# A change to a kernel

A Trainium2 kernel in raw Bass. Each change is traced through the code before it is run; then its result is given, and at the end why.

## The inputs

From the reference program:

~~~python
kernel_name = 'mk_gps_d2_gnn_r16_e1eab3'
~~~

The reference program's inputs, by name, type and shape:

~~~text
x: float32 [3125, 256]
src: int32 [50000]
dst: int32 [50000]
edge_weight: float32 [50000]
L0_gnn_W1: float32 [256, 256]
L0_gnn_b1: float32 [256]
L0_gnn_W2: float32 [256, 256]
L0_gnn_b2: float32 [256]
L0_mix_w_qkv: float32 [768, 256, 5]
L0_mix_bn_gamma: float32 [768]
L0_mix_bn_beta: float32 [768]
L0_mix_w_dw: float32 [768, 1, 5]
L0_mix_w_pw: float32 [768, 32, 1]
L0_mix_w_res: float32 [256, 512, 1]
L0_mix_b_res: float32 [256]
L0_ffn_Wr: float32 [256, 8]
L0_ffn_br: float32 [8]
L0_ffn_W1: float32 [8, 256, 512]
L0_ffn_b1: float32 [8, 512]
L0_ffn_W2: float32 [8, 512, 256]
L0_ffn_b2: float32 [8, 256]
L0_ffn_gamma: float32 [256]
L0_ffn_beta: float32 [256]
L1_gnn_W1: float32 [256, 1024]
L1_gnn_b1: float32 [1024]
L1_gnn_W2: float32 [1024, 256]
L1_gnn_b2: float32 [256]
L1_mix_kln_weight: float32 [8, 1, 32]
L1_mix_kln_bias: float32 [8, 1, 32]
L1_mix_vln_weight: float32 [8, 1, 32]
L1_mix_vln_bias: float32 [8, 1, 32]
L1_ffn_gate_w: float32 [256, 16]
L1_ffn_gate_b: float32 [16]
L1_ffn_w1: float32 [16, 256, 512]
L1_ffn_b1: float32 [16, 512]
L1_ffn_w2: float32 [16, 512, 256]
L1_ffn_b2: float32 [16, 256]
L1_ffn_gamma: float32 [256]
L1_ffn_beta: float32 [256]
~~~

## The kernel

This version passes the check below. Parts that the changes do not touch are left out, as marked.

~~~python
import math
from contextlib import ExitStack
import numpy as np
import concourse.bass as bass
from concourse import mybir
F32 = mybir.dt.float32
I32 = mybir.dt.int32
U32 = mybir.dt.uint32
BF16 = mybir.dt.bfloat16
ALU = mybir.AluOpType
ACT = mybir.ActivationFunctionType
AX = mybir.AxisListType
ds = bass.ds
P = 128
N = 3125
D = 256
KD = D // P
E = 50000
U = 5
T = -(-N // P)
NP = T * P
NI = T // U
TAIL = N - (T - 1) * P
assert T % U == 0
C = 4
GE = C * P
B = 4
G = -(-E // (GE * B)) * B
GB = G // B
W = 96
MAXR = -(-N // W)
NA = NP + P
BIG = 16384.0
CH = U * P
HALF = CH // 2
NCH = NP // CH
TD = 3 * D
KQ = TD // P
# ... lines 39 to 41 left out
TOPK = 2
TILES1 = (TOPK * N + E1 * (P - 1)) // P
PAIRS = -(-TILES1 // 2)
SLOTS = 2 * PAIRS * P
HC = 32
HEADS = D // HC
CAPACITY = float(math.ceil(N * 1.25 / E0))
NORMS = ("l0", "f0", "f0z", "l1", "f1", "f1z")
MAXNORM = float(np.float32(1.0 - 1e-5))
ATANH_MAX = math.atanh(MAXNORM)
TINY = 1e-30
class Asked:
    def __init__(self, engine, asked, answered):
        self.engine, self.asked, self.answered, self.n = engine, asked, answered, 0
    def ask(self, instruction):
        self.n += 1
        instruction.then_inc(self.asked, 1)
        self.engine.wait_ge(self.answered, self.n)
    def take(self):
        self.n += 1
        self.engine.wait_ge(self.asked, self.n)
    def give(self, instruction):
        instruction.then_inc(self.answered, 1)
class Chain:
    def __init__(self, engine, semaphore):
        self.engine, self.semaphore = engine, semaphore
        self.before, self.n, self.base = 0, 0, None
    def __call__(self, instruction):
        instruction.then_inc(self.semaphore, 1)
        self.n += 1
        at = self.before + self.n
        self.engine.wait_ge(self.semaphore, at if self.base is None else self.base + at)
    def enter(self, i, per):
        self.before, self.n, self.per, self.base = self.before + self.n, 0, per, i * per
    def leave(self, times):
        assert self.n == self.per, (self.n, self.per)
        self.before, self.n, self.base = self.before + self.per * times, 0, None
def kernel_body(nc, A, out):
    with ExitStack() as ctx:
        def sb(name, shape, dt=F32):
            return ctx.enter_context(nc.sbuf_tensor(name, shape, dt))
        semaphores = {}
        def S(name):
            if name not in semaphores:
                semaphores[name] = ctx.enter_context(nc.semaphore(name))
            return semaphores[name]
        X = sb("X", [P, T, D])
        big = sb("big", [P, KD * NP + (KD + 1) * NA])
        XNT = big[:, 0:KD * NP].rearrange("p (k n) -> p k n", k=KD)
        ACC = big[:, KD * NP:KD * NP + (KD + 1) * NA].rearrange("p (k n) -> p k n", k=KD + 1)
        MB = sb("MB", [P, T, D])
        ident = sb("ident", [P, P])
        iota = sb("iota", [P, W])
        ones = sb("ones", [P, P])
        zeros = sb("zeros", [P, P])
        ones16 = sb("ones16", [P, P], BF16)
        blockones = sb("blockones", [P, P])
        before = sb("before", [P, P])
        pcol = sb("pcol", [P, 2])
        tables = sb("tables", [P, 4, (G + 1) * C])
        def table(k):
            return tables[:, k, :].rearrange("p (g c) -> p g c", c=C)
        idx = table(0).bitcast(I32)
# ... lines 105 to 108 left out
        base = sb("base", [1, G], I32)
        rounds = sb("rounds", [1, 1], I32)
        farthest = sb("farthest", [1, 1])
        idxs = sb("idxs", [P, U, C], I32)
        st = sb("st", [P, T, 6])
        mv = sb("mv", [P, T, 2])
        rs = sb("rs", [P, T])
        nm = sb("nm", [P, T])
        sc = sb("sc", [P, 8, T])
        valid = sb("valid", [P, T])
        dinvc = sb("dinvc", [P, T])
        NWORK = 20640
        work = sb("work", [P, NWORK])
        PS = ctx.enter_context(nc.psum_tensor("PS", [P, 8, 512], F32))
        xn_dram = nc.dram_tensor("xn_table", (NP, D), F32).ap()
        xe_dram = nc.dram_tensor("expert_rows", (SLOTS + TOPK * P, D), F32).ap()
        xs_dram = nc.dram_tensor("xs_table", (NP, D), F32).ap()
        def areas(*sizes, start=0):
            at, found = start, []
            for n in sizes:
                found.append(work[:, at:at + n])
                at += n
            assert at <= NWORK, at
            return found
        def v3(ap, b):
            return ap.rearrange("p (a b) -> p a b", b=b)
# ... lines 135 to 138 left out
        GATHER = B * C * D + 3 * C * W
        xb = v3(gflat[:, 0:U * D], D)
# ... lines 141 to 168 left out
        gb0 = v3(gb0_, D)
        wr = v3(f0r_[:, 0:KD * E0], E0)
        r0 = v3(f0r_[:, KD * E0:KD * E0 + 10 * E0], E0)
        ysum = f0r_[:, 120:122]
# ... lines 173 to 193 left out
        NTILE = 2 * PAIRS
# ... lines 195 to 211 left out
        gb1 = v3(gb1_, D)
        block = ctx.enter_context(nc.Block())
        def stage_end(eng, k):
            eng.drain().then_inc(S("stages"), 1)
            eng.wait_ge(S("stages"), 5 * k)
        def col(ap, t):
            return ap[:, ds(t, 1)]
        def tile_of(ap, t):
            return ap[:, ds(t, 1), :].rearrange("p a b -> p (a b)")
        def row(ap):
            return ap.rearrange("(a n) -> a n", a=1)
        full_groups, last_group = E // GE, E % GE
        def tiles_stats(src, i):
            for u in range(U):
                ins = nc.vector.bn_stats(tile_of(st, i * U + u), tile_of(src, i * U + u))
            return ins
        def ln_stats(v, ch, root, eps):
            for t in range(T):
                ins = nc.vector.bn_aggr(mv[:, t, :], st[:, t, :])
            ch(ins)
            root.ask(nc.vector.tensor_scalar(rs[:, :], mv[:, :, 1], eps, None, ALU.add))
            ch(nc.vector.reciprocal(rs[:, :], rs[:, :]))
            ch(nc.vector.scalar_tensor_tensor(out=nm[:, :], in0=mv[:, :, 0], scalar=-1.0, in1=rs[:, :],
                                              op0=ALU.mult, op1=ALU.mult))
        def root_of(fn, ap, scale=1.0):
            fn.take()
            fn.give(nc.scalar.activation(ap, ap, ACT.Sqrt, scale=scale))
        def ln_tiles_dve(v, s, scaled=None, extra=None):
            with v.Fori(0, NI) as i:
                for u in range(U):
                    t = i * U + u
                    v.wait_ge(S(s + "_tp"), t + 1)
                    nc.vector.tensor_scalar(xb[:, u, :], tile_of(X, t), col(rs, t), col(nm, t),
                                            ALU.mult, ALU.add).then_inc(S(s + "_xb"), 1)
                    if scaled is not None:
                        v.wait_ge(S(s + "_xb"), t + 1)
                        nc.vector.tensor_scalar(hb[:, u, :], xb[:, u, :], col(scaled, t), None,
                                                ALU.mult).then_inc(S(s + "_hb"), 1)
                if extra is not None:
                    for u in range(U):
                        extra(i, u, i * U + u)
        def ln_tiles_pe(pe, s, scaled=False, after=None):
            nc.tensor.sem_inc(S(s + "_tp"), U)
            with pe.Fori(0, NI) as i:
                for u in range(U):
                    t = i * U + u
                    pe.wait_ge(S(s + "_xb"), t + 1)
                    pe.wait_ge(S(s + "_free"), t + 1)
                    for k in range(KD):
                        ins = nc.tensor.transpose(PS[:, u, k * P:(k + 1) * P], xb[:, u, k * P:(k + 1) * P], ident[:, :])
                    if scaled:
                        pe.wait_ge(S(s + "_hb"), t + 1)
                        for k in range(KD):
                            ins = nc.tensor.transpose(PS[:, u, D + k * P:D + (k + 1) * P],
                                                      hb[:, u, k * P:(k + 1) * P], ident[:, :])
                        for m in range(KD):
                            nc.tensor.matmul(PS[:, 5 + m, 0:D], hb[:, u, m * P:(m + 1) * P], hb[:, u, :],
                                             start=False, stop=False, skip_group_check=True)
                            ins = nc.tensor.matmul(PS[:, 7, m:m + 1], hb[:, u, m * P:(m + 1) * P], ones[:, 0:1],
                                                   start=False, stop=False, skip_group_check=True)
                    ins.then_inc(S(s + "_tp"), 1)
                if after is not None:
                    for u in range(U):
                        after(i, u, i * U + u)
        def ln_tiles_act(act, s, table=None, scaled=False, free=None):
            nc.scalar.sem_inc(S(s + "_free"), U)
            if table is None:
                act.wait_ge(S("norms"), NORMS.index(s) + 1)
            with act.Fori(0, NI) as i:
                for u in range(U):
                    t = i * U + u
                    a, b = (rs, nm) if table is None else table
                    nc.scalar.activation(tile_of(MB, t), tile_of(X, t), ACT.Identity, bias=col(b, t),
                                         scale=col(a, t)).then_inc(S(s + "_mb"), 1)
                for u in range(U):
                    t = i * U + u
                    act.wait_ge(S(s + "_tp"), t + 1 + U)
                    ins = nc.scalar.activation(XNT[:, :, ds(t * P, P)], v3(PS[:, u, 0:D], P), ACT.Copy)
                    if scaled:
                        ins = nc.scalar.activation(H0T[:, :, ds(t * P, P)], v3(PS[:, u, D:2 * D], P), ACT.Copy)
                    ins.then_inc(S(s + "_free"), 1)
        def table_store(sp, s, dram):
            with sp.Fori(0, NI) as i:
                sp.wait_ge(S(s + "_mb"), i * U + U)
                sp.dma_start(dram.rearrange("(t p) d -> p t d", p=P)[:, ds(i * U, U), :],
                             MB[:, ds(i * U, U), :]).then_inc(S(s + "_table"), 16)
            sp.wait_ge(S(s + "_table"), 16 * NI)
        def gather_pool(pool, s, dram, r, b):
            for q in range(B):
                n = r * G + b * B + q
                nxt = (q + 1) % B
                pool.wait_ge(S(f"{s}_rows{nxt}"), (r * GB + b + (q + 1) // B) * (16 * C))
                nc.gpsimd.tensor_copy(idxs[:, nxt, :], tile_of(idx, b * B + q + 1)).then_inc(S(s + "_idxs"), 1)
                pool.wait_ge(S(s + "_sum"), n + 1)
                pool.wait_ge(S(s + "_idxs"), n + r + 1)
                nc.gpsimd.sem_inc(S("idxs_seen"), 1)
# ... lines 308 to 312 left out
        def first_indices(pool, s, r):
            if not isinstance(r, int):
                pool.wait_ge(S(s + "_idxs"), r * (G + 1))
                pool.sem_inc(S("idxs_seen"), 1)
            nc.gpsimd.tensor_copy(idxs[:, 0, :], tile_of(idx, 0)).then_inc(S(s + "_idxs"), 1)
        def gather_pe(pe, s, r, b, q, degrees):
            n = r * G + b * B + q
# ... lines 320 to 332 left out
        def windows(s, g, h, weighted):
            for j in range(C):
                at = rel[:, ds(g, 1), j:j + 1].rearrange("p a c -> p (a c)")
                wt_j = ewt[:, ds(g, 1), j:j + 1].rearrange("p a c -> p (a c)")
                if weighted:
                    nc.vector.tensor_scalar(oh16[:, h, j, :], iota[:, :], at, None, ALU.is_equal)
                    ins = nc.vector.tensor_scalar(oh[:, h, j, :], iota[:, :], at, wt_j, ALU.is_equal, ALU.mult)
                else:
                    ins = nc.vector.tensor_scalar(oh[:, h, j, :], iota[:, :], at, None, ALU.is_equal)
            ins.then_inc(S(s + "_oh"), 1)
        def gather_dve(v, s, r, b, q, weighted, step=None):
            g = b * B + q
            planes = KD + 1 if weighted else KD
            windows(s, g + 1, (q + 1) % 2, weighted)
            if step:
                step(b, q)
            v.wait_ge(S(s + "_sum"), r * G + g + 1 + B)
            start = v.value_load(base[0:1, ds(g, 1)], min_val=0, max_val=N)
            into = ACC[:, 0:planes, ds(start, W)]
            nc.vector.tensor_tensor(into, into, v3(PS[:, 5 + q % 2, 0:planes * W], W), ALU.add)\
                .then_inc(S(s + "_added"), 1)
            v.wait_ge(S(s + "_added"), r * G + g + 1 + 2)
        def next_round(v, s, r):
            nc.vector.tensor_scalar(rel[:, 0:G, :], rel[:, 0:G, :], -float(W), None, ALU.add)\
                .then_inc(S(s + "_round"), 1)
            nc.vector.tensor_scalar(base[:, :], base[:, :], float(W), float(N), ALU.add, ALU.min)\
                .then_inc(S(s + "_round"), 1)
            v.wait_ge(S(s + "_round"), r * 2 + 2)
        def gather_pool_all(pool, s, dram):
            first_indices(pool, s, 0)
            with pool.Fori(0, GB) as b:
                gather_pool(pool, s, dram, 0, b)
            more = pool.value_load(rounds[0:1, 0:1], min_val=1, max_val=MAXR)
            with pool.If(more > 1):
                with pool.Fori(1, more) as r:
                    first_indices(pool, s, r)
                    with pool.Fori(0, GB) as b:
                        gather_pool(pool, s, dram, r, b)
        def gather_pe_all(pe, s, degrees, step):
            nc.tensor.sem_inc(S(s + "_sum"), B)
            with pe.Fori(0, GB) as b:
                for q in range(B):
                    gather_pe(pe, s, 0, b, q, degrees)
                    step(b, q)
            more = pe.value_load(rounds[0:1, 0:1], min_val=1, max_val=MAXR)
            with pe.If(more > 1):
                with pe.Fori(1, more) as r:
                    with pe.Fori(0, GB) as b:
                        for q in range(B):
                            gather_pe(pe, s, r, b, q, degrees)
# ... lines 383 to 397 left out
        def slot(u):
            return PS[:, u % 4, 0:D]
        def slot_free(t, u):
            return t + 1 + {0: 4, 4: 1}.get(u, 0)
        def bank(u):
            return PS[:, u, 0:D]
        def up_pe(pe, s, c, weights, rhs, at0, units):
            for m, w in enumerate(weights):
                for h in range(2):
                    n = m * 2 + h
                    pe.wait_ge(S(s + "_upfree"), at0 + n + 1)
                    for k in range(KD):
                        ins = nc.tensor.matmul(PS[:, 4 + n % 4, 0:HALF], w[k], rhs(k, c * CH + h * HALF),
                                               start=k == 0, stop=k == KD - 1)
                    ins.then_inc(S(s + "_up"), 1)
        def up_act(act, s, c, units, at0, func, bias, into):
            for m in range(units // 2):
                for h in range(2):
                    n = m * 2 + h
                    act.wait_ge(S(s + "_up"), at0 + n + 1)
                    nc.scalar.activation(into(m)[:, h * HALF:(h + 1) * HALF], PS[:, 4 + n % 4, 0:HALF], func,
                                         bias=bias(m)).then_inc(S(s + "_upfree"), 1)
        def epilogue_act(act, s):
            act.wait_ge(S("norms"), NORMS.index(s) + 1)
            with act.Fori(0, NI) as i:
                for u in range(U):
                    t = i * U + u
                    nc.scalar.activation(tile_of(MB, t), tile_of(MB, t), ACT.Identity, bias=col(nm, t),
                                         scale=col(rs, t)).then_inc(S("mbn"), 1)
        def epilogue_dve(v, ch, s, gb, last):
            with v.Fori(0, NI) as i:
                ch.enter(i, 3)
                v.wait_ge(S("mbn"), i * U + U + (T if last else 0))
                mb = MB[:, ds(i * U, U), :]
                xx = X[:, ds(i * U, U), :]
                ch(nc.vector.tensor_tensor(mb, mb, gb[:, 0:1, :].to_broadcast((P, U, D)), ALU.mult))
                if last:
                    ch(nc.vector.tensor_tensor(mb, mb, gb[:, 1:2, :].to_broadcast((P, U, D)), ALU.add))
                ch(nc.vector.tensor_tensor(xx, xx, mb, ALU.add))
                if last:
                    v.sem_inc(S("x_final"), 1)
                else:
                    ch(tiles_stats(X, i))
            ch.leave(NI)
        @block.sync
        def _(sp):
            def load(dst, src, name):
                sp.dma_start(dst, src).then_inc(S(name), 16)
# ... lines 446 to 529 left out
        def _(pool):
# ... lines 531 to 546 left out
            pool.wait_ge(S("consts"), 6)
            nc.gpsimd.memset(ones[:, :], 1.0).then_inc(S("consts"), 1)
            nc.gpsimd.memset(zeros[:, :], 0.0).then_inc(S("consts"), 1)
            nc.gpsimd.memset(ones16[:, :], 1.0).then_inc(S("consts"), 1)
            nc.gpsimd.iota(iota[:, :], pattern=[[1, W]], base=0, channel_multiplier=0,
# ... lines 552 to 556 left out
            nc.gpsimd.affine_select(out=before[:, :], in_=before[:, :], compare_op=ALU.is_ge, fill=0.0,
                                    base=-1, pattern=[[1, P]], channel_multiplier=-1).then_inc(S("consts"), 1)
            nc.gpsimd.memset(rel[:, :, :], -1.0).then_inc(S("consts"), 1)
            nc.gpsimd.memset(ewt[:, :, :], 0.0).then_inc(S("consts"), 1)
            nc.gpsimd.memset(idx[:, G, :], 0).then_inc(S("consts"), 1)
            nc.gpsimd.memset(ACC[:, :, :], 0.0).then_inc(S("consts"), 1)
            nc.gpsimd.memset(H0T[:, :, NP:NP + P], 0.0).then_inc(S("consts"), 1)
            stage_end(pool, 1)
            stage_end(pool, 2)
            gather_pool_all(pool, "g0", xn_dram)
            stage_end(pool, 3)
            stage_end(pool, 4)
            nc.gpsimd.memset(ACC[:, 0:KD, :], 0.0)
            pool.wait_ge(S("w_f0n"), 32)
            pool.wait_ge(S("f0_free"), T + U)
            pool.wait_ge(S("f0_xb"), T)
            with pool.Fori(0, NI) as i:
                xx = X[:, ds(i * U, U), :]
                nc.gpsimd.tensor_tensor(xx, xx, gb0[:, 1:2, :].to_broadcast((P, U, D)), ALU.add)\
                    .then_inc(S("x_beta"), 1)
            stage_end(pool, 5)
            stage_end(pool, 6)
            gather_pool_all(pool, "g1", xs_dram)
            stage_end(pool, 7)
            stage_end(pool, 8)
            stage_end(pool, 9)
            pool.wait_ge(S("f1_slots"), 1)
            pool.wait_ge(S("slots_zero"), 16 * KD)
            for t in range(T):
                if t >= U:
                    pool.wait_ge(S(f"f1_rows{t % U}"), t // U * 16 * TOPK)
                for k in range(TOPK):
                    nc.gpsimd.indirect_dma_start(
                        out=xe_dram, out_offset=bass.IndirectOffsetOnAxis(ap=slots[:, k, t:t + 1], axis=0),
                        in_=MB[:, t, :], in_offset=None).then_inc(S(f"f1_rows{t % U}"), 16)
            for u in range(U):
                pool.wait_ge(S(f"f1_rows{u}"), NI * 16 * TOPK)
            nc.gpsimd.sem_inc(S("f1_scattered"), 1)
            nc.gpsimd.sem_inc(S("f1_ys_free"), 2)
# ... lines 596 to 598 left out
                    pool.sem_inc(S("idxs_seen"), 1)
# ... lines 600 to 613 left out
                    pool.sem_inc(S("idxs_seen"), 1)
# ... lines 615 to 620 left out
        def _(act):
# ... lines 622 to 628 left out
            ln_tiles_act(act, "l0", scaled=True)
# ... lines 630 to 633 left out
            def mixer_relu(t):
                act.wait_ge(S("mix_conv"), t + 1)
                act.wait_ge(S("mix_hh"), t + 1)
                for j in range(KQ):
                    nc.scalar.activation(hh[:, 2 + j, :], PS[:, j // 4, (j % 4) * P:(j % 4 + 1) * P], ACT.Relu,
                                         bias=bnt[:, j:j + 1], scale=bns[:, j:j + 1]).then_inc(S("mix_h"), 1)
                act.wait_ge(S("mix_h"), t * KQ + KQ)
                nc.scalar.activation(hsq, hh[:, 2:8, :], ACT.Square)
# ... lines 642 to 656 left out
                act.sem_inc(S("act_seen"), 1)
# ... lines 658 to 674 left out
            with act.Fori(0, NI) as i:
# ... lines 676 to 680 left out
                for u in range(U):
                    t = i * U + u
                    act.wait_ge(S("n0_y"), t + 1)
                    nc.scalar.activation(hb[:, u, :], tile_of(MB, t), ACT.Square,
                                         accum_out=col(sc[:, 1, :], t)).then_inc(S("n0_ss"), 1)
            root_of(fn, sc[:, 1, :])
            stage_end(act, 4)
            root_of(fn, rs[:, :])
            ln_tiles_act(act, "f0")
# ... lines 690 to 692 left out
                fn.give(nc.scalar.activation(r0[0:1, 2, 0:n], r0[0:1, 1, 0:n], ACT.Exp))
            nc.scalar.sem_inc(S("f0_upfree"), 4)
            act.wait_ge(S("w_f0"), 16 * 8)
            with act.Fori(0, NCH) as c:
                act.wait_ge(S("f0_dn"), c * U + U)
                for e in range(TOPK):
                    up_act(act, "f0", c, 8, c * 16 + 8 * e, ACT.Gelu,
                           lambda m: f0b1_[:, 4 * e + m:4 * e + m + 1], lambda m: f0h[:, e, m, :])
            root_of(fn, rs[:, :])
            epilogue_act(act, "f0z")
            stage_end(act, 5)
            root_of(fn, dinvc[:, :])
            root_of(fn, rs[:, :])
            act.wait_ge(S("norms"), NORMS.index("l1") + 1)
            ln_tiles_act(act, "l1", table=(sc[:, 0, :], sc[:, 1, :]))
            stage_end(act, 6)
            for c in range(-(-T // 4)):
# ... lines 710 to 727 left out
            ln_tiles_act(act, "f1")
# ... lines 729 to 732 left out
            def copy_xt(n, k):
                act.wait_ge(S("f1_tx"), n + 1 + 2)
                nc.scalar.activation(xt[:, k, :, :], v3(PS[:, k, 0:D], P), ACT.Copy).then_inc(S("f1_xt"), 1)
# ... lines 736 to 745 left out
                for k in range(2):
                    copy_xt(i * 2 + 2 + k, k)
            stage_end(act, 10)
            root_of(fn, rs[:, :])
            epilogue_act(act, "f1z")
        @block.tensor
        def _(pe):
            pe.wait_ge(S("consts"), 18)
# ... lines 754 to 759 left out
            nc.tensor.transpose(PS[0:1, 3, 0:G], gb2[:, 0:1], ident[0:G, 0:G])
            nc.tensor.transpose(PS[0:1, 3, P:P + G], gb2[:, 1:2], ident[0:G, 0:G]).then_inc(S("tab_t"), 1)
            stage_end(pe, 1)
            for m in range(KD):
# ... lines 764 to 766 left out
            ln_tiles_pe(pe, "l0", scaled=True)
            for m in range(KD):
                nc.tensor.matmul(PS[:, 5 + m, 0:P], zeros[:, :], ident[:, :], start=False, stop=True, skip_group_check=True)
            nc.tensor.matmul(PS[:, 7, 0:KD], zeros[:, :], ident[:, 0:KD], start=False, stop=True,
                             skip_group_check=True).then_inc(S("gram"), 1)
            pe.wait_ge(S("w_conv"), 16 * 3)
            pe.wait_ge(S("gram_sb"), 2)
# ... lines 774 to 791 left out
            def mixer_conv(t):
                for j in range(KQ):
                    for k in range(KD):
                        ins = nc.tensor.matmul(PS[:, j // 4, (j % 4) * P:(j % 4 + 1) * P],
                                               wc[:, k, j * P:(j + 1) * P], H0T[:, k, ds(t * P, P)],
                                               start=k == 0, stop=k == KD - 1)
                ins.then_inc(S("mix_conv"), 1)
# ... lines 799 to 847 left out
                    ins.then_inc(S("n0_mm"), 1)
            stage_end(pe, 4)
            ln_tiles_pe(pe, "f0")
            pe.wait_ge(S("f0_ysum"), 1)
            pe.wait_ge(S("w_router"), 32)
            for k in range(KD):
                ins = nc.tensor.matmul(PS[0:1, 5, 0:E0], ysum[:, k:k + 1], wr[:, k, :], start=k == 0, stop=k == KD - 1)
            ins.then_inc(S("route_mm"), 1)
            pe.wait_ge(S("routed"), 1)
            nc.tensor.matmul(PS[:, 3, 0:TOPK], ones[0:1, :], r0[0:1, 8, 0:TOPK], start=True, stop=True)\
                .then_inc(S("route_mm"), 1)
            nc.tensor.sem_inc(S("f0_dn"), U)
            pe.wait_ge(S("w_f0"), 16 * 8)
# ... lines 861 to 875 left out
            ln_tiles_pe(pe, "l1")
# ... lines 877 to 889 left out
            def mixer1_pe(t, q):
                if q == 3:
                    pe.wait_ge(S("m1_z"), t + 1)
                    for m in range(KD):
                        nc.tensor.matmul(PS[:, 0, m * P:(m + 1) * P], zb[:, m * P:(m + 1) * P], zb[:, m * P:(m + 1) * P],
                                         start=False, stop=False, skip_group_check=True)
                        nc.tensor.matmul(PS[:, 2, m:m + 1], zb[:, m * P:(m + 1) * P], ones[:, 0:1],
                                         start=False, stop=False, skip_group_check=True)
                    nc.tensor.matmul(PS[:, 1, 0:D], ones[:, :], zb[:, 0:D],
                                     start=False, stop=False, skip_group_check=True).then_inc(S("m1_mm"), 1)
# ... lines 900 to 924 left out
            def gate_pe(i, u, t):
                pe.wait_ge(S("f1_stg"), t + 1)
                ins = nc.tensor.matmul(PS[:, u, D:D + E1], ones[0:1, :], grow_[0:1, :], start=True, stop=False)
                for k in range(KD):
                    ins = nc.tensor.matmul(PS[:, u, D:D + E1], stg2[:, u, k, :], gate[:, k, :],
                                           start=False, stop=k == KD - 1)
                ins.then_inc(S("f1_gate"), 1)
            ln_tiles_pe(pe, "f1", after=gate_pe)
# ... lines 933 to 938 left out
            def transpose_x(n, k):
                pe.wait_ge(S(f"f1_xs{k}"), 16 + (n - k) * 8)
                for m in range(KD):
                    ins = nc.tensor.transpose(PS[:, k, m * P:(m + 1) * P], xs[:, k, m * P:(m + 1) * P], ident[:, :])
                ins.then_inc(S("f1_tx"), 1)
# ... lines 944 to 973 left out
        def _(v):
# ... lines 975 to 1016 left out
            ch(nc.vector.scalar_tensor_tensor(out=lo, in0=lo, scalar=1.0, in1=fac, op0=ALU.add, op1=ALU.subtract))
            ch(nc.vector.scalar_tensor_tensor(out=lo, in0=n, scalar=0.05, in1=lo, op0=ALU.is_lt, op1=ALU.mult))
            ch(nc.vector.tensor_tensor(fac, fac, lo, ALU.add))
            v.sem_inc(S("norms"), 1)
            stage_end(v, 1)
            ln_tiles_dve(v, "l0", scaled=fac)
            v.wait_ge(S("gram"), 1)
# ... lines 1024 to 1097 left out
            with v.Fori(0, NI) as i:
# ... lines 1099 to 1104 left out
                for u in range(U):
                    t = i * U + u
                    v.wait_ge(S("n0_mm"), t + 1 + U)
                    nc.vector.tensor_copy(tile_of(MB, t), bank(u)).then_inc(S("n0_ps"), 1)
                    v.wait_ge(S("n0_ps"), t + 1 + U)
                    nc.vector.scalar_tensor_tensor(out=tile_of(MB, t), in0=tile_of(MB, t), scalar=0.2,
                                                   in1=tile_of(MB, t), op0=ALU.mult, op1=ALU.max).then_inc(S("n0_y"), 1)
            v.wait_ge(S("n0_ss"), T)
            fn.ask(nc.vector.tensor_scalar(b, b, 1e-24, None, ALU.max))
# ... lines 1114 to 1122 left out
            ch.leave(NI)
            stage_end(v, 4)
            ln_stats(v, ch, fn, 1e-5)
            v.sem_inc(S("norms"), 1)
            ln_tiles_dve(v, "f0")
            v.wait_ge(S("f0_free"), T + U)
            ch(nc.vector.tensor_reduce(out=ysum, in_=XNT[:, :, 0:N], axis=AX.X, op=ALU.add))
            nc.vector.tensor_scalar(ysum, ysum, 1.0 / N, None, ALU.mult).then_inc(S("f0_ysum"), 1)
            v.wait_ge(S("route_mm"), 1)
            v.wait_ge(S("w_router"), 32)
            R = lambda k, n=E0: r0[0:1, k, 0:n]
            ch(nc.vector.tensor_tensor(R(3), R(0), PS[0:1, 5, 0:E0], ALU.add))
            for k in range(2):
# ... lines 1136 to 1149 left out
            ch(nc.vector.reciprocal(r0[0:1, 8, 0:1], R(6, 1)))
            ch(nc.vector.tensor_tensor(r0[0:1, 8, 1:2], r0[0:1, 8, 0:1], R(2, 1), ALU.mult))
            v.sem_inc(S("routed"), 1)
            v.wait_ge(S("route_mm"), 2)
            ch(nc.vector.tensor_copy(wexp, PS[:, 3, 0:TOPK]))
            v.wait_ge(S("w_f0"), 16 * 8)
            for e in range(TOPK):
# ... lines 1157 to 1159 left out
                                              scalar=wexp[0:1, 1:2], in1=f0row_[0:1, 2 * D:3 * D],
                                              op0=ALU.mult, op1=ALU.add))
            v.sem_inc(S("f0_w2s"), 1)
            diag = v3(gflat[:, 0:NP], P)
            eye = ident[:, :].rearrange("p (a n) -> p a n", a=1).to_broadcast((P, T, P))
            ch(nc.vector.tensor_tensor(diag, v3(ACC[:, KD, 0:NP], P), eye, ALU.mult))
            ch(nc.vector.tensor_reduce(out=dinvc[:, :], in_=diag, axis=AX.X, op=ALU.add))
            nc.vector.sem_inc(S("f0_dfree"), U)
            with v.Fori(0, NCH) as c:
                for u in range(U):
                    t = c * U + u
                    v.wait_ge(S("f0_dn"), t + 1 + U)
                    nc.vector.tensor_tensor(tile_of(MB, t), tile_of(MB, t), slot(u), ALU.add)\
                        .then_inc(S("f0_dfree"), 1)
                v.wait_ge(S("f0_dfree"), c * U + 2 * U)
                ch.enter(c, 1)
                ch(tiles_stats(MB, c))
            ch.leave(NCH)
            ln_stats(v, ch, fn, 1e-5)
            v.sem_inc(S("norms"), 1)
            v.wait_ge(S("w_f0n"), 32)
            v.wait_ge(S("x_beta"), NI)
            epilogue_dve(v, ch, "f0z", gb0, False)
            stage_end(v, 5)
            nc.vector.tensor_scalar(rel[:, 0:G, :], rel0[:, :, :], 0.0, None, ALU.add)
            nc.vector.tensor_copy(base[:, :], base0[:, :])
# ... lines 1186 to 1190 left out
            ln_stats(v, ch, fn, 1e-5)
            ch(nc.vector.tensor_tensor(sc[:, 0, :], rs[:, :], dinvc[:, :], ALU.mult))
            ch(nc.vector.tensor_tensor(sc[:, 1, :], nm[:, :], dinvc[:, :], ALU.mult))
            v.sem_inc(S("norms"), 1)
            ln_tiles_dve(v, "l1")
            stage_end(v, 6)
            c1 = Chain(v, S("dve_mix1"))
# ... lines 1198 to 1247 left out
            with v.Fori(0, NCH) as c:
                for u in range(U):
                    t = c * U + u
                    v.wait_ge(S("g1_dn"), t + 1)
                    nc.vector.tensor_copy(stg1[:, u, :, :], XNT[:, :, ds(t * P, P)]).then_inc(S("g1_stg"), 1)
                for u in range(U):
                    t = c * U + u
# ... lines 1255 to 1260 left out
            ch.leave(NCH)
            stage_end(v, 8)
            ln_stats(v, ch, fn, 1e-5)
            v.sem_inc(S("norms"), 1)
            def gate_dve(i, u, t):
                v.wait_ge(S("f1_free"), t + 1 + U)
                v.wait_ge(S("f1_gate"), t + 1)
                nc.vector.tensor_copy(stg2[:, u, :, :], XNT[:, :, ds(t * P, P)]).then_inc(S("f1_stg"), 1)
                v.wait_ge(S("f1_gate"), t + 1 + U)
                nc.vector.tensor_copy(tile_of(lg, t), PS[:, u, D:D + E1]).then_inc(S("f1_lg"), 1)
            ln_tiles_dve(v, "f1", extra=gate_dve)
            v.wait_ge(S("f1_lg"), T)
# ... lines 1273 to 1285 left out
            def by_node(ap):
                return ap.rearrange("p (t a) -> p t a", a=1).to_broadcast((P, T, E1))
            def by_expert(ap, n=T):
                return ap.rearrange("p (a e) -> p a e", a=1).to_broadcast((P, n, E1))
# ... lines 1290 to 1341 left out
            def expert_weights(n, k):
                e = v.value_load(eji[0:1, ds(n, 1)], min_val=0, max_val=E1 - 1)
                nc.vector.tensor_copy(b1s[:, k, :], tile_of(b1t, e))
                nc.vector.tensor_copy(w1s_[:, k * KD * F1:(k + 1) * KD * F1],
                                      e_w1[:, ds(e, 1), :, :].rearrange("p a k f -> p (a k f)")).then_inc(S("f1_w"), 1)
            def pick_bias(n, k):
                nc.vector.tensor_scalar(sel[0:96, k, :], ej_[0:96, ds(n, 1)].to_broadcast((96, P)),
                                        pcol[0:96, 1:2], None, ALU.is_equal).then_inc(S("f1_sel"), 1)
# ... lines 1350 to 1363 left out
                    nc.vector.tensor_copy(ys[:, k, :], PS[:, 6 + k, 0:D]).then_inc(S("f1_ys"), 1)
                    pick_bias(n + 2, k)
            stage_end(v, 10)
            nc.vector.sem_inc(S("f1_cmb"), U)
            with v.Fori(0, NI) as i:
                for k in range(TOPK):
                    for u in range(U):
                        t = i * U + u
                        if k == 0:
                            v.wait_ge(S(f"f1_rows{u}"), (NI + i + 1) * 16 * TOPK)
                        ins = nc.vector.scalar_tensor_tensor(out=tile_of(MB, t), in0=cmb[:, u, k, :],
                                                             scalar=col((p1, p2)[k], t), in1=tile_of(MB, t),
                                                             op0=ALU.mult, op1=ALU.add)
                        ins.then_inc(S("f1_cmb" if k else "f1_cmb0"), 1)
                    if k == 0:
                        v.wait_ge(S("f1_cmb0"), i * U + U)
                v.wait_ge(S("f1_cmb"), i * U + 2 * U)
                ch.enter(i, 1)
                ch(tiles_stats(MB, i))
            ch.leave(NI)
            ln_stats(v, ch, fn, 1e-5)
            v.sem_inc(S("norms"), 1)
            v.wait_ge(S("w_f1n"), 32)
            epilogue_dve(v, ch, "f1z", gb1, True)
def kernel(**inputs):
    import concourse.bacc as bacc
    from concourse.bass_utils import run_bass_kernel_spmd
    a = {k: np.asarray(v) for k, v in inputs.items()}
    channels = np.arange(TD).reshape(HEADS, 3, HC).transpose(1, 0, 2).reshape(-1)
    pointwise = a["L0_mix_w_pw"][channels, :, 0].reshape(TD // HC, HC, HC).transpose(0, 2, 1).reshape(TD, HC)
    def by_partition(v):
        return np.swapaxes(v.reshape(*v.shape[:-1], -1, P), -1, -2)
    laid = {
        "x": a["x"], "src": a["src"], "dst": a["dst"], "edge_weight": a["edge_weight"],
        "g0_w1": a["L0_gnn_W1"].T, "g0_b1": a["L0_gnn_b1"], "g0_w2": a["L0_gnn_W2"].T, "g0_b2": a["L0_gnn_b2"],
        "wc": a["L0_mix_w_qkv"][channels, :, 2].T,
        "bn_gamma": by_partition(a["L0_mix_bn_gamma"][channels]), "bn_beta": by_partition(a["L0_mix_bn_beta"][channels]),
        "w_dw": by_partition(a["L0_mix_w_dw"][channels, 0, 2]), "w_pw": pointwise,
        "w_res": a["L0_mix_w_res"][:, :, 0].T, "b_res": a["L0_mix_b_res"],
        "f0_wr": a["L0_ffn_Wr"], "f0_br": a["L0_ffn_br"], "f0_w1": a["L0_ffn_W1"], "f0_b1": by_partition(a["L0_ffn_b1"]),
        "f0_w2": a["L0_ffn_W2"], "f0_b2": a["L0_ffn_b2"], "f0_gamma": a["L0_ffn_gamma"], "f0_beta": a["L0_ffn_beta"],
        "g1_w1": a["L1_gnn_W1"], "g1_b1": by_partition(a["L1_gnn_b1"]), "g1_w2": a["L1_gnn_W2"], "g1_b2": a["L1_gnn_b2"],
        "m1_kw": by_partition(a["L1_mix_kln_weight"].reshape(-1)), "m1_kb": by_partition(a["L1_mix_kln_bias"].reshape(-1)),
        "m1_vw": a["L1_mix_vln_weight"].reshape(-1), "m1_vb": a["L1_mix_vln_bias"].reshape(-1),
        "f1_wg": a["L1_ffn_gate_w"], "f1_bg": a["L1_ffn_gate_b"], "f1_w1": a["L1_ffn_w1"], "f1_b1": by_partition(a["L1_ffn_b1"]),
        "f1_w2": a["L1_ffn_w2"], "f1_b2": a["L1_ffn_b2"], "f1_gamma": a["L1_ffn_gamma"], "f1_beta": a["L1_ffn_beta"],
    }
    laid = {k: np.ascontiguousarray(v) for k, v in laid.items()}
    nc = bacc.Bacc("TRN2", target_bir_lowering=False, num_devices=1)
    dram = {k: nc.dram_tensor(f"in_{k}", v.shape, mybir.dt.from_np(v.dtype), kind="ExternalInput").ap()
            for k, v in laid.items()}
    out = nc.dram_tensor("out_x", (N, D), F32, kind="ExternalOutput").ap()
    kernel_body(nc, dram, out)
    got = run_bass_kernel_spmd(nc, [{f"in_{k}": v for k, v in laid.items()}], core_ids=[0])
    return got.results[0]["out_x"]
~~~

## The check

Each version is built for the chip and then run in the instruction-level simulator with its race detector on. The run must end, and the outputs must be finite and agree with the reference within bounds. A version can fail by a data race, a semaphore race, a deadlock, NaN or inf, wrong values, a read of memory that it has not written, or a refusal by the build. The simulator fills memory that was never written with NaN and refuses most reads of bytes that still belong to an earlier tile.

## Change 1, to the kernel above

~~~diff
--- before.py
+++ after.py
@@ -46,7 +46,6 @@
 HC = 32
 HEADS = D // HC
 CAPACITY = float(math.ceil(N * 1.25 / E0))
-NORMS = ("l0", "f0", "f0z", "l1", "f1", "f1z")
 MAXNORM = float(np.float32(1.0 - 1e-5))
 ATANH_MAX = math.atanh(MAXNORM)
 TINY = 1e-30
@@ -112,6 +111,10 @@
         idxs = sb("idxs", [P, U, C], I32)
         st = sb("st", [P, T, 6])
         mv = sb("mv", [P, T, 2])
+        st5 = sb("st5", [P, U, 6])
+        mv5 = sb("mv5", [P, U, 2])
+        rs5 = sb("rs5", [P, U])
+        nm5 = sb("nm5", [P, U])
         rs = sb("rs", [P, T])
         nm = sb("nm", [P, T])
         sc = sb("sc", [P, 8, T])
@@ -241,6 +244,8 @@
                 for u in range(U):
                     t = i * U + u
                     v.wait_ge(S(s + "_tp"), t + 1)
+                    if s != "l1":
+                        v.wait_ge(S(s + "_mb"), t + 1)
                     nc.vector.tensor_scalar(xb[:, u, :], tile_of(X, t), col(rs, t), col(nm, t),
                                             ALU.mult, ALU.add).then_inc(S(s + "_xb"), 1)
                     if scaled is not None:
@@ -251,6 +256,8 @@
                     for u in range(U):
                         extra(i, u, i * U + u)
         def ln_tiles_pe(pe, s, scaled=False, after=None):
+            if s == "f0":
+                nc.tensor.matmul(PS[:, 7, 0:KD], zeros[:, :], ident[:, 0:KD], start=True, stop=False, skip_group_check=True)
             nc.tensor.sem_inc(S(s + "_tp"), U)
             with pe.Fori(0, NI) as i:
                 for u in range(U):
@@ -259,6 +266,10 @@
                     pe.wait_ge(S(s + "_free"), t + 1)
                     for k in range(KD):
                         ins = nc.tensor.transpose(PS[:, u, k * P:(k + 1) * P], xb[:, u, k * P:(k + 1) * P], ident[:, :])
+                    if s == "f0":
+                        for m in range(KD):
+                            ins = nc.tensor.matmul(PS[:, 7, m:m + 1], xb[:, u, m * P:(m + 1) * P], ones[:, 0:1],
+                                                   start=False, stop=False, skip_group_check=True)
                     if scaled:
                         pe.wait_ge(S(s + "_hb"), t + 1)
                         for k in range(KD):
@@ -273,16 +284,23 @@
                 if after is not None:
                     for u in range(U):
                         after(i, u, i * U + u)
-        def ln_tiles_act(act, s, table=None, scaled=False, free=None):
+        def ln_tiles_pool(pool, s):
+            nc.gpsimd.sem_inc(S(s + "_mb"), U)
+            with pool.Fori(0, NI) as i:
+                for u in range(U):
+                    t = i * U + u
+                    pool.wait_ge(S(s + "_xb"), t + 1)
+                    pool.sem_inc(S("idxs_seen"), 1)
+                    nc.gpsimd.tensor_copy(tile_of(MB, t), xb[:, u, :]).then_inc(S(s + "_mb"), 1)
+        def ln_tiles_act(act, s, table=None, scaled=False):
             nc.scalar.sem_inc(S(s + "_free"), U)
-            if table is None:
-                act.wait_ge(S("norms"), NORMS.index(s) + 1)
+            if table is not None:
+                nc.scalar.sem_inc(S(s + "_mb"), U)
             with act.Fori(0, NI) as i:
-                for u in range(U):
+                for u in range(U if table is not None else 0):
                     t = i * U + u
-                    a, b = (rs, nm) if table is None else table
-                    nc.scalar.activation(tile_of(MB, t), tile_of(X, t), ACT.Identity, bias=col(b, t),
-                                         scale=col(a, t)).then_inc(S(s + "_mb"), 1)
+                    nc.scalar.activation(tile_of(MB, t), tile_of(X, t), ACT.Identity, bias=col(table[1], t),
+                                         scale=col(table[0], t)).then_inc(S(s + "_mb"), 1)
                 for u in range(U):
                     t = i * U + u
                     act.wait_ge(S(s + "_tp"), t + 1 + U)
@@ -292,7 +310,7 @@
                     ins.then_inc(S(s + "_free"), 1)
         def table_store(sp, s, dram):
             with sp.Fori(0, NI) as i:
-                sp.wait_ge(S(s + "_mb"), i * U + U)
+                sp.wait_ge(S(s + "_mb"), i * U + 2 * U)
                 sp.dma_start(dram.rearrange("(t p) d -> p t d", p=P)[:, ds(i * U, U), :],
                              MB[:, ds(i * U, U), :]).then_inc(S(s + "_table"), 16)
             sp.wait_ge(S(s + "_table"), 16 * NI)
@@ -417,28 +435,41 @@
                     act.wait_ge(S(s + "_up"), at0 + n + 1)
                     nc.scalar.activation(into(m)[:, h * HALF:(h + 1) * HALF], PS[:, 4 + n % 4, 0:HALF], func,
                                          bias=bias(m)).then_inc(S(s + "_upfree"), 1)
-        def epilogue_act(act, s):
-            act.wait_ge(S("norms"), NORMS.index(s) + 1)
-            with act.Fori(0, NI) as i:
-                for u in range(U):
-                    t = i * U + u
-                    nc.scalar.activation(tile_of(MB, t), tile_of(MB, t), ACT.Identity, bias=col(nm, t),
-                                         scale=col(rs, t)).then_inc(S("mbn"), 1)
-        def epilogue_dve(v, ch, s, gb, last):
-            with v.Fori(0, NI) as i:
-                ch.enter(i, 3)
-                v.wait_ge(S("mbn"), i * U + U + (T if last else 0))
-                mb = MB[:, ds(i * U, U), :]
-                xx = X[:, ds(i * U, U), :]
-                ch(nc.vector.tensor_tensor(mb, mb, gb[:, 0:1, :].to_broadcast((P, U, D)), ALU.mult))
-                if last:
-                    ch(nc.vector.tensor_tensor(mb, mb, gb[:, 1:2, :].to_broadcast((P, U, D)), ALU.add))
-                ch(nc.vector.tensor_tensor(xx, xx, mb, ALU.add))
-                if last:
-                    v.sem_inc(S("x_final"), 1)
-                else:
-                    ch(tiles_stats(X, i))
-            ch.leave(NI)
+        def root_act(act, base, i):
+            act.wait_ge(S("ln_var"), base + i + 1)
+            nc.scalar.activation(rs5[:, :], rs5[:, :], ACT.Sqrt).then_inc(S("ln_root"), 1)
+        def epilogue_act(act, base, i):
+            root_act(act, base, i)
+            act.wait_ge(S("ln_scale"), base + i + 1)
+            act.sem_inc(S("act_seen"), 1)
+            for u in range(U):
+                ins = nc.scalar.activation(tile_of(MB, i * U + u), tile_of(MB, i * U + u), ACT.Identity,
+                                           bias=nm5[:, u:u + 1], scale=rs5[:, u:u + 1])
+            ins.then_inc(S("mbn"), 1)
+        def epilogue_dve(v, ch, base, i, gb, last):
+            for u in range(U):
+                ins = nc.vector.bn_stats(st5[:, u, :], tile_of(MB, i * U + u))
+            ch(ins)
+            for u in range(U):
+                ins = nc.vector.bn_aggr(mv5[:, u, :], st5[:, u, :])
+            ch(ins)
+            nc.vector.tensor_scalar(rs5[:, :], mv5[:, :, 1], 1e-5, None, ALU.add).then_inc(S("ln_var"), 1)
+            v.wait_ge(S("ln_root"), base + i + 1)
+            ch(nc.vector.reciprocal(rs5[:, :], rs5[:, :]))
+            nc.vector.scalar_tensor_tensor(out=nm5[:, :], in0=mv5[:, :, 0], scalar=-1.0, in1=rs5[:, :],
+                                           op0=ALU.mult, op1=ALU.mult).then_inc(S("ln_scale"), 1)
+            v.wait_ge(S("mbn"), base + i + 1)
+            mb = MB[:, ds(i * U, U), :]
+            xx = X[:, ds(i * U, U), :]
+            ch(nc.vector.tensor_tensor(mb, mb, gb[:, 0:1, :].to_broadcast((P, U, D)), ALU.mult))
+            if last:
+                ch(nc.vector.tensor_tensor(mb, mb, gb[:, 1:2, :].to_broadcast((P, U, D)), ALU.add))
+            ch(nc.vector.tensor_tensor(xx, xx, mb, ALU.add))
+            if last:
+                v.sem_inc(S("x_final"), 1)
+            else:
+                ch(tiles_stats(X, i))
+        EPILOGUE = 6
         @block.sync
         def _(sp):
             def load(dst, src, name):
@@ -562,13 +593,14 @@
             nc.gpsimd.memset(ACC[:, :, :], 0.0).then_inc(S("consts"), 1)
             nc.gpsimd.memset(H0T[:, :, NP:NP + P], 0.0).then_inc(S("consts"), 1)
             stage_end(pool, 1)
+            ln_tiles_pool(pool, "l0")
             stage_end(pool, 2)
             gather_pool_all(pool, "g0", xn_dram)
             stage_end(pool, 3)
             stage_end(pool, 4)
+            ln_tiles_pool(pool, "f0")
             nc.gpsimd.memset(ACC[:, 0:KD, :], 0.0)
             pool.wait_ge(S("w_f0n"), 32)
-            pool.wait_ge(S("f0_free"), T + U)
             pool.wait_ge(S("f0_xb"), T)
             with pool.Fori(0, NI) as i:
                 xx = X[:, ds(i * U, U), :]
@@ -579,6 +611,7 @@
             gather_pool_all(pool, "g1", xs_dram)
             stage_end(pool, 7)
             stage_end(pool, 8)
+            ln_tiles_pool(pool, "f1")
             stage_end(pool, 9)
             pool.wait_ge(S("f1_slots"), 1)
             pool.wait_ge(S("slots_zero"), 16 * KD)
@@ -693,17 +726,20 @@
                 fn.give(nc.scalar.activation(r0[0:1, 2, 0:n], r0[0:1, 1, 0:n], ACT.Exp))
             nc.scalar.sem_inc(S("f0_upfree"), 4)
             act.wait_ge(S("w_f0"), 16 * 8)
-            with act.Fori(0, NCH) as c:
+            def f0_up(c):
                 act.wait_ge(S("f0_dn"), c * U + U)
                 for e in range(TOPK):
                     up_act(act, "f0", c, 8, c * 16 + 8 * e, ACT.Gelu,
                            lambda m: f0b1_[:, 4 * e + m:4 * e + m + 1], lambda m: f0h[:, e, m, :])
-            root_of(fn, rs[:, :])
-            epilogue_act(act, "f0z")
+            f0_up(0)
+            with act.Fori(1, NCH) as c:
+                f0_up(c)
+                epilogue_act(act, 0, c - 1)
+            epilogue_act(act, 0, NCH - 1)
             stage_end(act, 5)
             root_of(fn, dinvc[:, :])
             root_of(fn, rs[:, :])
-            act.wait_ge(S("norms"), NORMS.index("l1") + 1)
+            act.wait_ge(S("l1_norms"), 1)
             ln_tiles_act(act, "l1", table=(sc[:, 0, :], sc[:, 1, :]))
             stage_end(act, 6)
             for c in range(-(-T // 4)):
@@ -746,8 +782,8 @@
                 for k in range(2):
                     copy_xt(i * 2 + 2 + k, k)
             stage_end(act, 10)
-            root_of(fn, rs[:, :])
-            epilogue_act(act, "f1z")
+            with act.Fori(0, NI) as i:
+                epilogue_act(act, NCH, i)
         @block.tensor
         def _(pe):
             pe.wait_ge(S("consts"), 18)
@@ -848,6 +884,8 @@
                     ins.then_inc(S("n0_mm"), 1)
             stage_end(pe, 4)
             ln_tiles_pe(pe, "f0")
+            nc.tensor.matmul(PS[:, 7, 0:KD], zeros[:, :], ident[:, 0:KD], start=False, stop=True,
+                             skip_group_check=True).then_inc(S("route_mm"), 1)
             pe.wait_ge(S("f0_ysum"), 1)
             pe.wait_ge(S("w_router"), 32)
             for k in range(KD):
@@ -1017,7 +1055,6 @@
             ch(nc.vector.scalar_tensor_tensor(out=lo, in0=lo, scalar=1.0, in1=fac, op0=ALU.add, op1=ALU.subtract))
             ch(nc.vector.scalar_tensor_tensor(out=lo, in0=n, scalar=0.05, in1=lo, op0=ALU.is_lt, op1=ALU.mult))
             ch(nc.vector.tensor_tensor(fac, fac, lo, ALU.add))
-            v.sem_inc(S("norms"), 1)
             stage_end(v, 1)
             ln_tiles_dve(v, "l0", scaled=fac)
             v.wait_ge(S("gram"), 1)
@@ -1123,12 +1160,10 @@
             ch.leave(NI)
             stage_end(v, 4)
             ln_stats(v, ch, fn, 1e-5)
-            v.sem_inc(S("norms"), 1)
             ln_tiles_dve(v, "f0")
-            v.wait_ge(S("f0_free"), T + U)
-            ch(nc.vector.tensor_reduce(out=ysum, in_=XNT[:, :, 0:N], axis=AX.X, op=ALU.add))
-            nc.vector.tensor_scalar(ysum, ysum, 1.0 / N, None, ALU.mult).then_inc(S("f0_ysum"), 1)
             v.wait_ge(S("route_mm"), 1)
+            nc.vector.tensor_scalar(ysum, PS[:, 7, 0:KD], 1.0 / N, None, ALU.mult).then_inc(S("f0_ysum"), 1)
+            v.wait_ge(S("route_mm"), 2)
             v.wait_ge(S("w_router"), 32)
             R = lambda k, n=E0: r0[0:1, k, 0:n]
             ch(nc.vector.tensor_tensor(R(3), R(0), PS[0:1, 5, 0:E0], ALU.add))
@@ -1150,7 +1185,7 @@
             ch(nc.vector.reciprocal(r0[0:1, 8, 0:1], R(6, 1)))
             ch(nc.vector.tensor_tensor(r0[0:1, 8, 1:2], r0[0:1, 8, 0:1], R(2, 1), ALU.mult))
             v.sem_inc(S("routed"), 1)
-            v.wait_ge(S("route_mm"), 2)
+            v.wait_ge(S("route_mm"), 3)
             ch(nc.vector.tensor_copy(wexp, PS[:, 3, 0:TOPK]))
             v.wait_ge(S("w_f0"), 16 * 8)
             for e in range(TOPK):
@@ -1165,6 +1200,8 @@
             ch(nc.vector.tensor_tensor(diag, v3(ACC[:, KD, 0:NP], P), eye, ALU.mult))
             ch(nc.vector.tensor_reduce(out=dinvc[:, :], in_=diag, axis=AX.X, op=ALU.add))
             nc.vector.sem_inc(S("f0_dfree"), U)
+            v.wait_ge(S("w_f0n"), 32)
+            v.wait_ge(S("x_beta"), NI)
             with v.Fori(0, NCH) as c:
                 for u in range(U):
                     t = c * U + u
@@ -1172,14 +1209,9 @@
                     nc.vector.tensor_tensor(tile_of(MB, t), tile_of(MB, t), slot(u), ALU.add)\
                         .then_inc(S("f0_dfree"), 1)
                 v.wait_ge(S("f0_dfree"), c * U + 2 * U)
-                ch.enter(c, 1)
-                ch(tiles_stats(MB, c))
+                ch.enter(c, EPILOGUE)
+                epilogue_dve(v, ch, 0, c, gb0, False)
             ch.leave(NCH)
-            ln_stats(v, ch, fn, 1e-5)
-            v.sem_inc(S("norms"), 1)
-            v.wait_ge(S("w_f0n"), 32)
-            v.wait_ge(S("x_beta"), NI)
-            epilogue_dve(v, ch, "f0z", gb0, False)
             stage_end(v, 5)
             nc.vector.tensor_scalar(rel[:, 0:G, :], rel0[:, :, :], 0.0, None, ALU.add)
             nc.vector.tensor_copy(base[:, :], base0[:, :])
@@ -1191,7 +1223,7 @@
             ln_stats(v, ch, fn, 1e-5)
             ch(nc.vector.tensor_tensor(sc[:, 0, :], rs[:, :], dinvc[:, :], ALU.mult))
             ch(nc.vector.tensor_tensor(sc[:, 1, :], nm[:, :], dinvc[:, :], ALU.mult))
-            v.sem_inc(S("norms"), 1)
+            v.sem_inc(S("l1_norms"), 1)
             ln_tiles_dve(v, "l1")
             stage_end(v, 6)
             c1 = Chain(v, S("dve_mix1"))
@@ -1261,7 +1293,6 @@
             ch.leave(NCH)
             stage_end(v, 8)
             ln_stats(v, ch, fn, 1e-5)
-            v.sem_inc(S("norms"), 1)
             def gate_dve(i, u, t):
                 v.wait_ge(S("f1_free"), t + 1 + U)
                 v.wait_ge(S("f1_gate"), t + 1)
@@ -1364,6 +1395,7 @@
                     nc.vector.tensor_copy(ys[:, k, :], PS[:, 6 + k, 0:D]).then_inc(S("f1_ys"), 1)
                     pick_bias(n + 2, k)
             stage_end(v, 10)
+            v.wait_ge(S("w_f1n"), 32)
             nc.vector.sem_inc(S("f1_cmb"), U)
             with v.Fori(0, NI) as i:
                 for k in range(TOPK):
@@ -1378,13 +1410,9 @@
                     if k == 0:
                         v.wait_ge(S("f1_cmb0"), i * U + U)
                 v.wait_ge(S("f1_cmb"), i * U + 2 * U)
-                ch.enter(i, 1)
-                ch(tiles_stats(MB, i))
+                ch.enter(i, EPILOGUE)
+                epilogue_dve(v, ch, NCH, i, gb1, True)
             ch.leave(NI)
-            ln_stats(v, ch, fn, 1e-5)
-            v.sem_inc(S("norms"), 1)
-            v.wait_ge(S("w_f1n"), 32)
-            epilogue_dve(v, ch, "f1z", gb1, True)
 def kernel(**inputs):
     import concourse.bacc as bacc
     from concourse.bass_utils import run_bass_kernel_spmd
~~~

### Trace

1. The diff, hunk by hunk.
- `NORMS` goes.
- `st5`, `mv5`, `rs5`, `nm5` are added in SBUF.
- `ln_tiles_dve` waits on `_mb` except for "l1".
- `ln_tiles_pe` gains a sum into bank 7, columns 0:2, for "f0".
- `ln_tiles_pool` is new: it copies `xb` to `MB` and increments `_mb`.
- `ln_tiles_act` writes `MB` only with a table.
- `table_store` waits U more.
- The epilogues become per-chunk, with `ln_var`, `ln_root`, `ln_scale`, `mbn`, and `EPILOGUE = 6`.
- Pool calls the new helper for l0, f0 and f1, and drops its `f0_free` wait.
- ACT interleaves `f0_up` with epilogues; `l1_norms` replaces `norms` for l1.
- PE adds a closing zero matmul with a `route_mm` increment.
- DVE drops its `f0_free` wait and the `XNT` reduction, and takes `ysum` from bank 7. The `route_mm` thresholds rise by one.
- The `x_beta` and `w_f0n` waits move before the chunk loop, and the `w_f1n` wait moves up.

2. Space. N=3125 gives T=25, NP=3200, NI=NCH=5, NA=3328, G=100. In floats per partition: `X` 6400, `big` 6400+9984=16384, `MB` 6400, `work` 20640, together 49824. Constants add 802, tables 1616, `base`/`rounds`/`farthest` 102, `idxs` 20, `st` 150, `mv` 50, and `rs`, `nm`, `sc`, `valid`, `dinvc` 300. That is 52864 floats, or 211456 bytes; the new 50 floats bring it to 211656. The Trainium skill's SBUF page puts usable space near 208 KiB, 212992 bytes. Unless lines 105 to 108 allocate more, it fits.

3. Chain count. The non-last epilogue calls `ch` for bn_stats, bn_aggr, reciprocal, multiply, X add and tiles_stats: 6. The last one calls stats, aggr, reciprocal, multiply, beta add, X add: 6. `leave` asserts 6 and is satisfied in both places.

4. Epilogue handshake. For chunk 0, DVE raises `ln_var` to 1; ACT takes the root and raises `ln_root` to 1; DVE raises `ln_scale` to 1; ACT normalises five tiles and raises `mbn` to 1. Chunk 2 uses 3, and chunk 4 uses 5. The f1 pass starts at base NCH=5 and ends at 10. DVE rewrites `rs5` only after `mbn`, so ACT's reads are closed by `v.wait_ge(S("mbn"), base + i + 1)`.

5. Does the interleave deadlock? ACT runs f0_up(0), then f0_up(1), epilogue 0, and so on, then epilogue 4. f0_up(1) waits `f0_dn` for 10, the initial 5 plus chunk 0's five tiles. DVE frees chunk 0's slots before its own epilogue, so PE can finish them. While DVE waits in epilogue 0, ACT needs only PE's up results for chunk 1, whose banks ACT itself frees. Then epilogue 0 runs and DVE goes on. No cycle shows in the printed lines; lines 861 to 875 are left out.

6. Bank 7. The opening matmul uses `start=True` over columns 0:2, which clears the bank's bits and writes zeros, setting them; later matmuls use `start=False` and add. The operands are [128,128] by [128,1] in SBUF, legal for PE. DVE reads after `route_mm` 1 and PE waits `f0_ysum` before going on. `route_mm` then counts 2 for the router and 3 for the broadcast, matching the new thresholds.

7. Is `XNT` still ordered before the f0 up matmuls, with DVE's `f0_free` wait removed? ACT's copies precede `fn.give(... ACT.Exp)` on ACT, a strict FIFO queue; DVE's routing uses the Exp result, and PE waits `routed`. Lines 1136 to 1149 are left out, but the printed Exp answer and the later `f0_upfree` sit behind the copies. No fault is established.

8. Padding in the new sum. The old reduction stopped at `0:N`; the new one adds all 25 tiles, including 75 padding rows of `xb`. If `X` is zero there, `nm` and `xb` are zero and the result agrees. Whether lines 1114 to 1122 keep those rows zero is not printed. This stays a possible wrong value, undecided.

9. Pool's `xb` reads and reuse inside the loop. `f0_mb` starts at 5. For t=0 DVE waits 1; for t=5 it waits 6, meaning the copy of tile 0 from slot 0 is done; for t=24 it waits 25, meaning 20 copies done. Inside the loop each slot is protected. After the loop the copies of tiles 20 to 24, which read slots 0 to 4, have not been awaited by DVE.

10. Who next writes those bytes? `xb = v3(gflat[:, 0:U * D], D)` is columns 0:1280 of `gflat`. In the same stage DVE executes `diag = v3(gflat[:, 0:NP], P)` and writes it with `tensor_tensor(diag, ...)`, columns 0:3200, covering all five slots. What orders Pool's last five reads before that write? DVE passes `route_mm` 1, 2, 3, `routed` and `w_f0`. `route_mm` comes from PE, which waits `f0_xb`, `f0_free`, `f0_ysum`, `w_router` and, before the third count, `routed`, none from Pool. `f0_xb` is DVE's own increment. The Exp answer comes from ACT, whose f0 path waits on `f0_tp`, not Pool. Pool's only later signals are `x_beta`, after the copies, and the next stage end.

11. The candidate closing line is `v.wait_ge(S("x_beta"), NI)`. It now stands after `diag` and after its reduction into `dinvc`, just before the chunk loop. It therefore orders `MB`'s copies before the residual add and Pool's X update before the epilogue, but not `xb`'s reads before `diag`. SP's `w_f0` loads are hidden; no printed line gives them a Pool dependency. Before the change `xb` had only PE as reader here, and PE was covered through `f0_free`. So GpSimd's reads and VectorE's write are unordered. Timing would usually separate them, but the Trainium skill's overview says engines synchronise only through semaphores, and a race detector asks for that order.

12. Remaining uses. Pool's beta add waits `f0_xb` for T, and ACT no longer reads X in f0, so the dropped `f0_free` wait is harmless. `table_store` waits i*5+10, matching the initial 5. The f1 scatter reads `MB` after Pool's stage end 9 drain. For l0 and f1, any reuse of `xb`'s columns of `gflat` after the loop and before the stage end would lie in left-out lines.

13. Weighing. The unordered pair on `gflat` columns 0:1280 follows from printed lines and holds on every schedule, save for a hidden dependency of `w_f0` or the routing lines on Pool. The padding sum is only possible and ranks second. The forecast is a data race at the `diag` write in stage 5.

Verdict before the run: it fails with a data race (chance of passing: 14 in 100).

### Result

The version failed with a data race.

~~~text
RaceCondition: Single-core race (core 0)
WRITE(work) without proper synchronization with prior op READ(work) which is Pool instruction #578, but this WRITE is only synchronized with Pool instructions through #577.
Prior Instruction I-686 :  PL TensorCopy out=[dt.float32@MB_set:R[Pool_tmp_691][[6400, 128], [1, 256]]] in=[dt.float32@work_set:[[20640, 128], [1, 256]]]  update:S[f0_mb]++1
Current Instruction I-5749 : DVE TensorTensor out=[dt.float32@work_set:[[20640, 128], [1, 3200]]] in=[dt.float32@big_set+13056:[[16384, 128], [1, 3200]], dt.float32@ident_set:[[128, 128], [0, 25], [1, 128]]] op=AluOpType.mult  update:S[dve]++1
~~~

## Trying a fix

Steps 9 to 11 found this: Pool #578 copies tile 20 from `xb` slot 0; DVE's last `f0_mb` wait, 25, covers only tiles 0 to 19. The write is `diag`. A final count of T + U in `ln_tiles_dve` also guards l0 and f1, where later reuse is likely.

~~~diff
--- before.py
+++ after.py
@@ -256,4 +256,6 @@
                     for u in range(U):
                         extra(i, u, i * U + u)
+            if s != "l1":
+                v.wait_ge(S(s + "_mb"), T + U)
         def ln_tiles_pe(pe, s, scaled=False, after=None):
             if s == "f0":
~~~

The count ends at 5 + 25 = 30, so DVE passes only after every Pool copy and before `diag`. Pool's copies need only `xb` increments already issued, so no cycle arises, and no space or chain count changes. The remaining risk is a later fault hidden by this one: padding rows in the bank 7 sum, or another engine's reuse of `xb` on left-out lines. Those are less likely than a pass. Chance of passing: 79 in 100.

The patched version passed the check.

The run confirms that a full `f0_mb` count before `diag` closes the race; the patched version was not run on a chip. The order is real but wider than needed: the wait stands before the f0 routing, which reads nothing that Pool's copies read or write in the printed lines. The failing run had passed l0 without it. The l0 and f1 waits rest on a guess at left-out lines. For the reported pair a wait just before `diag` would do.

## Why change 1 failed

The rule, from the Trainium skill's overview page, is that engines are ordered only through semaphores. Before the change DVE itself waited for `f0_free` at T + U, which ACT raised after PE's transposes, the only readers of `xb` in that stage. The change makes Pool a second reader, and no wait of DVE before `diag` covers its last five copies. A chip has no other order either: a late copy would put `diag` values into `MB`. How often that happens is not run.

The trace in hindsight. The forecast was right, and steps 9 to 11 decided it.

Step 4 is false where it says "DVE rewrites `rs5` only after `mbn`". The in-place `reciprocal` rewrites `rs5` after `ln_root` and before `mbn`; the `ln_root` wait orders it after ACT's Sqrt, and `mbn` protects the reads of the scale by the five activations.

Step 10 is false where it says "DVE passes `route_mm` 1, 2, 3, `routed`". DVE raises `routed`; PE waits for it.

Step 8's padding doubt is settled for the check: the patched version keeps that sum over 3200 rows and passed. Steps 5, 7 and 11 also leaned on left-out lines; the patched version's pass shows no fault behind 5 and 7, and the failing run confirms that nothing hidden ordered the pair of step 11.

To carry over. When a copy moves to another engine and reads a shared scratch buffer, check that the next write of those bytes is ordered after the last copies, by a wait of its own engine or through another engine; a ring primed with U, whose last wait asks for a count of T, leaves the final U copies unawaited after the loop.
